# Earlier load and bias of the residual input for the last GNN layer, with new staging buffers and moved b4 correction matmuls

A Trainium2 kernel in raw Bass, reviewed for correctness before it was run.

## The reference

~~~python
import numpy as np
import jax
import jax.numpy as jnp
def _softmax(x, axis=-1):
    return jax.nn.softmax(x, axis=axis)
def _gelu(x):
    return jax.nn.gelu(x, approximate=True)
def _silu(x):
    return jax.nn.silu(x)
def _sigmoid(x):
    return jax.nn.sigmoid(x)
def _layernorm(x, axis=-1, eps=1e-05):
    m = jnp.mean(x, axis=axis, keepdims=True)
    v = jnp.var(x, axis=axis, keepdims=True)
    return (x - m) / jnp.sqrt(v + eps)
def _scatter_add(tgt, idx, src, axis=0):
    return tgt.at[idx].add(src)
def _segment_sum(src, seg, n):
    return jax.ops.segment_sum(src, seg, n)
kernel_name = 'mk_gnn_ffn_d2_gnn_r32_607958'
def setup_inputs(seed: int=0):
    np.random.seed(seed)
    _w = jnp.asarray
    def _rec_inputs():
        import jax
        import jax.numpy as jnp
        _gk = jax.random.key(seed)
        x = -0.0003713 + 1 * jax.random.normal(jax.random.fold_in(_gk, 1), (3125, 256), jnp.float32)
        src = jax.random.randint(jax.random.fold_in(_gk, 2), (50000,), 0, 3125, jnp.int32)
        dst = jnp.minimum((3125 * jax.random.uniform(jax.random.fold_in(_gk, 3), (50000,)) ** 2.0).astype(jnp.int32), 99999)
        _o = jnp.argsort(dst, stable=True)
        src = src[_o]
        dst = dst[_o]
        return (x, src, dst)
    x, src, dst = _rec_inputs()
    def _L0_gnn_setup():
        import jax, jax.numpy as jnp
        import numpy as np
        BN_EPS = 1e-05
        CHANNELS = [256, 512, 1024, 512, 256]
        def _bn(h, gamma, beta):
            m = h.mean(axis=0)
            v = h.var(axis=0)
            return gamma * (h - m) * jax.lax.rsqrt(v + BN_EPS) + beta
        key = jax.random.key(seed)
        N, E = (50000, 25000)
        ks = jax.random.split(key, 16)
        inp = {'x': jax.random.normal(ks[0], (N, CHANNELS[0]), dtype=jnp.float32), 'edge_index': jax.random.randint(ks[1], (2, E), 0, N, dtype=jnp.int32), 'eps': jnp.float32(0.1)}
        for i in range(4):
            cin, cout = (CHANNELS[i], CHANNELS[i + 1])
            inp[f'W{i + 1}'] = jax.random.normal(ks[2 + 3 * i], (cin, cout), dtype=jnp.float32) * (1.0 / np.sqrt(cin))
            inp[f'b{i + 1}'] = jnp.zeros((cout,), dtype=jnp.float32)
            if i < 3:
                inp[f'g{i + 1}'] = jnp.ones((cout,), dtype=jnp.float32)
                inp[f'beta{i + 1}'] = jnp.zeros((cout,), dtype=jnp.float32)
        return inp
    _L0_gnn_all = _L0_gnn_setup()
    _L0_gnn_in = {k: v for k, v in _L0_gnn_all.items() if k in ('eps', 'W1', 'b1', 'g1', 'beta1', 'W2', 'b2', 'g2', 'beta2', 'W3', 'b3', 'g3', 'beta3', 'W4', 'b4')}
    del _L0_gnn_all
    def _L0_ffn_setup():
        import jax, jax.numpy as jnp
        import numpy as np
        N_EXPERTS = 8
        TOP_K = 2
        key = jax.random.key(seed)
        ks = jax.random.split(key, 5)
        B, T, C, E, H = (8, 64, 256, 8, 682)
        scale = 1.0 / np.sqrt(C)
        return {'x': jax.random.normal(ks[0], (B, T, C), dtype=jnp.float32), 'router_w': jax.random.normal(ks[1], (E, C), dtype=jnp.float32) * scale, 'w1': jax.random.normal(ks[2], (E, H, C), dtype=jnp.float32) * scale, 'w2': jax.random.normal(ks[3], (E, C, H), dtype=jnp.float32) * (1.0 / np.sqrt(H)), 'w3': jax.random.normal(ks[4], (E, H, C), dtype=jnp.float32) * scale}
    _L0_ffn_all = _L0_ffn_setup()
    _L0_ffn_in = {k: v for k, v in _L0_ffn_all.items() if k in ('router_w', 'w1', 'w2', 'w3')}
    del _L0_ffn_all
    def _L1_gnn_setup():
        import jax, jax.numpy as jnp
        import numpy as np
        N_NODES = 50000
        N_EDGES = 50000
        IN_DIM, OUT_DIM, N_HEADS = (256, 64, 4)
        EPS = 1e-12
        key = jax.random.key(seed)
        k1, k2, k3, k4, k5 = jax.random.split(key, 5)
        h = jax.random.normal(k1, (N_NODES, IN_DIM), dtype=jnp.float32)
        edge_index = jax.random.randint(k2, (2, N_EDGES), 0, N_NODES, dtype=jnp.int32)
        W = jax.random.normal(k3, (IN_DIM, OUT_DIM), dtype=jnp.float32) * 0.05
        Wl = jax.random.normal(k4, (N_HEADS, OUT_DIM), dtype=jnp.float32) * 0.05
        Wr = jax.random.normal(k5, (N_HEADS, OUT_DIM), dtype=jnp.float32) * 0.05
        b = jnp.zeros((OUT_DIM,), dtype=jnp.float32)
        return {'h': h, 'W': W, 'Wl': Wl, 'Wr': Wr, 'b': b, 'edge_index': edge_index}
    _L1_gnn_all = _L1_gnn_setup()
    _L1_gnn_in = {k: v for k, v in _L1_gnn_all.items() if k in ('W', 'Wl', 'Wr', 'b')}
    del _L1_gnn_all
    def _L1_ffn_setup():
        import jax, jax.numpy as jnp
        import numpy as np
        B, S, D = (8, 128, 256)
        H = 4 * D
        CAPACITY = 0.5
        key = jax.random.key(seed)
        ks = jax.random.split(key, 6)
        x = jax.random.normal(ks[0], (B, S, D), dtype=jnp.float32)
        attention_mask = jnp.zeros((B, 1, 1, S), dtype=jnp.float32)
        wr = jax.random.normal(ks[1], (D, 1), dtype=jnp.float32) * 0.02
        br = jnp.zeros((1,), dtype=jnp.float32)
        w1 = jax.random.normal(ks[2], (D, H), dtype=jnp.float32) * 0.02
        b1 = jnp.zeros((H,), dtype=jnp.float32)
        w2 = jax.random.normal(ks[3], (H, D), dtype=jnp.float32) * 0.02
        b2 = jnp.zeros((D,), dtype=jnp.float32)
        return {'x': x, 'attention_mask': attention_mask, 'wr': wr, 'br': br, 'w1': w1, 'b1': b1, 'w2': w2, 'b2': b2}
    _L1_ffn_all = _L1_ffn_setup()
    _L1_ffn_in = {k: v for k, v in _L1_ffn_all.items() if k in ('attention_mask', 'wr', 'br', 'w1', 'b1', 'w2', 'b2')}
    del _L1_ffn_all
    return {'x': x, 'src': src, 'dst': dst, 'L0_gnn_eps': _L0_gnn_in['eps'], 'L0_gnn_W1': _L0_gnn_in['W1'], 'L0_gnn_b1': _L0_gnn_in['b1'], 'L0_gnn_g1': _L0_gnn_in['g1'], 'L0_gnn_beta1': _L0_gnn_in['beta1'], 'L0_gnn_W2': _L0_gnn_in['W2'], 'L0_gnn_b2': _L0_gnn_in['b2'], 'L0_gnn_g2': _L0_gnn_in['g2'], 'L0_gnn_beta2': _L0_gnn_in['beta2'], 'L0_gnn_W3': _L0_gnn_in['W3'], 'L0_gnn_b3': _L0_gnn_in['b3'], 'L0_gnn_g3': _L0_gnn_in['g3'], 'L0_gnn_beta3': _L0_gnn_in['beta3'], 'L0_gnn_W4': _L0_gnn_in['W4'], 'L0_gnn_b4': _L0_gnn_in['b4'], 'L0_ffn_router_w': _L0_ffn_in['router_w'], 'L0_ffn_w1': _L0_ffn_in['w1'], 'L0_ffn_w2': _L0_ffn_in['w2'], 'L0_ffn_w3': _L0_ffn_in['w3'], 'L1_gnn_W': _L1_gnn_in['W'], 'L1_gnn_Wl': _L1_gnn_in['Wl'], 'L1_gnn_Wr': _L1_gnn_in['Wr'], 'L1_gnn_b': _L1_gnn_in['b'], 'L1_ffn_attention_mask': _L1_ffn_in['attention_mask'], 'L1_ffn_wr': _L1_ffn_in['wr'], 'L1_ffn_br': _L1_ffn_in['br'], 'L1_ffn_w1': _L1_ffn_in['w1'], 'L1_ffn_b1': _L1_ffn_in['b1'], 'L1_ffn_w2': _L1_ffn_in['w2'], 'L1_ffn_b2': _L1_ffn_in['b2']}
def reference(x, src, dst, L0_gnn_eps, L0_gnn_W1, L0_gnn_b1, L0_gnn_g1, L0_gnn_beta1, L0_gnn_W2, L0_gnn_b2, L0_gnn_g2, L0_gnn_beta2, L0_gnn_W3, L0_gnn_b3, L0_gnn_g3, L0_gnn_beta3, L0_gnn_W4, L0_gnn_b4, L0_ffn_router_w, L0_ffn_w1, L0_ffn_w2, L0_ffn_w3, L1_gnn_W, L1_gnn_Wl, L1_gnn_Wr, L1_gnn_b, L1_ffn_attention_mask, L1_ffn_wr, L1_ffn_br, L1_ffn_w1, L1_ffn_b1, L1_ffn_w2, L1_ffn_b2):
    import jax
    import jax.numpy as jnp
    def _L0_gnn_ref(x, edge_index, eps, W1, b1, g1, beta1, W2, b2, g2, beta2, W3, b3, g3, beta3, W4, b4):
        import jax, jax.numpy as jnp
        import numpy as np
        BN_EPS = 1e-05
        CHANNELS = [256, 512, 1024, 512, 256]
        def _bn(h, gamma, beta):
            m = h.mean(axis=0)
            v = h.var(axis=0)
            return gamma * (h - m) * jax.lax.rsqrt(v + BN_EPS) + beta
        src, dst = (edge_index[0], edge_index[1])
        agg = jax.ops.segment_sum(x[src], dst, num_segments=x.shape[0])
        h = (1.0 + eps) * x + agg
        h = jax.nn.elu(_bn(h @ W1 + b1, g1, beta1))
        h = jax.nn.elu(_bn(h @ W2 + b2, g2, beta2))
        h = jax.nn.elu(_bn(h @ W3 + b3, g3, beta3))
        return h @ W4 + b4
    def _L0_ffn_ref(x, router_w, w1, w2, w3):
        import jax, jax.numpy as jnp
        import numpy as np
        N_EXPERTS = 8
        TOP_K = 2
        B, T, C = x.shape
        flat = x.reshape(-1, C)
        logits = flat @ router_w.T
        probs = jax.nn.softmax(logits, axis=-1)
        topk_probs, topk_idx = jax.lax.top_k(probs, TOP_K)
        topk_probs = topk_probs / (jnp.sum(topk_probs, axis=-1, keepdims=True) + 1e-09)
        onehot = jax.nn.one_hot(topk_idx, N_EXPERTS, dtype=flat.dtype)
        gates = jnp.einsum('nk,nke->ne', topk_probs, onehot)
        h1 = jnp.einsum('nc,ehc->neh', flat, w1)
        h3 = jnp.einsum('nc,ehc->neh', flat, w3)
        h = jax.nn.silu(h1) * h3
        y = jnp.einsum('neh,ech->nec', h, w2)
        out = jnp.einsum('ne,nec->nc', gates, y)
        return out.reshape(B, T, C)
    def _L1_gnn_ref(h, W, Wl, Wr, b, edge_index):
        import jax, jax.numpy as jnp
        import numpy as np
        N_NODES = 50000
        N_EDGES = 50000
        IN_DIM, OUT_DIM, N_HEADS = (256, 64, 4)
        EPS = 1e-12
        N = h.shape[0]
        H = Wl.shape[0]
        x = h @ W
        el = x @ Wl.T
        er = x @ Wr.T
        src, dst = (edge_index[0], edge_index[1])
        e = el[src] + er[dst]
        e = jnp.exp(jax.nn.leaky_relu(e, negative_slope=0.2))
        rowsum = jax.ops.segment_sum(e, src, num_segments=N)
        w = e / jnp.maximum(rowsum, EPS)[src]
        heads = [jax.ops.segment_sum(w[:, hd:hd + 1] * x[dst], src, num_segments=N) for hd in range(H)]
        out = jnp.stack(heads, axis=1)
        out = jax.nn.elu(out + b)
        return out.reshape(N, H * x.shape[1])
    def _L1_ffn_ref(x, attention_mask, wr, br, w1, b1, w2, b2):
        import jax, jax.numpy as jnp
        import numpy as np
        B, S, D = (8, 128, 256)
        H = 4 * D
        CAPACITY = 0.5
        b, s, d = x.shape
        weights = (jnp.einsum('bsd,do->bso', x, wr) + br)[..., 0]
        k = max(1, int(CAPACITY * s))
        kk = k - 1 if k > 1 else 1
        _, idx = jax.lax.top_k(weights, k)
        sel_idx = idx[:, :kk]
        sel = jnp.take_along_axis(x, sel_idx[:, :, None], axis=1)
        h = jax.nn.gelu(jnp.einsum('bkd,dh->bkh', sel, w1) + b1)
        y = jnp.einsum('bkh,hd->bkd', h, w2) + b2
        w_sel = jnp.take_along_axis(weights, sel_idx, axis=1)
        y = y * w_sel[..., None]
        batch_idx = jnp.arange(b)[:, None]
        processed = jnp.zeros_like(x).at[batch_idx, sel_idx].set(y)
        return processed + x
    edge_index = jnp.stack([src, dst])
    x = x + _L0_gnn_ref(_layernorm(x, axis=-1), edge_index, L0_gnn_eps, L0_gnn_W1, L0_gnn_b1, L0_gnn_g1, L0_gnn_beta1, L0_gnn_W2, L0_gnn_b2, L0_gnn_g2, L0_gnn_beta2, L0_gnn_W3, L0_gnn_b3, L0_gnn_g3, L0_gnn_beta3, L0_gnn_W4, L0_gnn_b4)
    x = x + _L0_ffn_ref(_layernorm(x, axis=-1)[None], L0_ffn_router_w, L0_ffn_w1, L0_ffn_w2, L0_ffn_w3)[0]
    x = x + _L1_gnn_ref(_layernorm(x, axis=-1), L1_gnn_W, L1_gnn_Wl, L1_gnn_Wr, L1_gnn_b, edge_index)
    x = x + _L1_ffn_ref(_layernorm(x, axis=-1)[None], L1_ffn_attention_mask, L1_ffn_wr, L1_ffn_br, L1_ffn_w1, L1_ffn_b1, L1_ffn_w2, L1_ffn_b2)[0]
    return x
_drawn_inputs = setup_inputs
def setup_inputs(seed=0):
    import zlib
    import numpy as np
    out = dict(_drawn_inputs(seed))
    spreads = {'L0_gnn_b1': (0.0, 0.8),
     'L0_gnn_g1': (1.0, 0.2),
     'L0_gnn_beta1': (0.0, 0.1),
     'L0_gnn_b2': (0.0, 0.8),
     'L0_gnn_g2': (1.0, 0.2),
     'L0_gnn_beta2': (0.0, 0.1),
     'L0_gnn_b3': (0.0, 0.8),
     'L0_gnn_g3': (1.0, 0.2),
     'L0_gnn_beta3': (0.0, 0.1),
     'L0_gnn_b4': (0.0, 0.1),
     'L1_gnn_b': (0.0, 0.1),
     'L1_ffn_b1': (0.0, 0.8),
     'L1_ffn_b2': (0.0, 0.694)}
    factors = {'L1_gnn_Wl': 5.433, 'L1_ffn_wr': 4.362, 'L1_ffn_w1': 4.805, 'L1_ffn_w2': 4.501}
    for name, (base, spread) in spreads.items():
        noise = np.random.default_rng([zlib.crc32(name.encode()), seed]).standard_normal(out[name].shape)
        drawn = base * np.exp(spread * noise) if base else spread * noise
        out[name] = jnp.asarray(drawn.astype(out[name].dtype))
    for name, factor in factors.items():
        out[name] = (out[name] * factor).astype(out[name].dtype)
    return out
~~~

## The kernel before

This version passed the check below.

Parts that the change does not touch are left out, as marked.

~~~python
from contextlib import ExitStack
import concourse.bass as bass
from concourse import mybir
F32 = mybir.dt.float32
F16 = mybir.dt.float16
I32 = mybir.dt.int32
U32 = mybir.dt.uint32
ALU = mybir.AluOpType
ACT = mybir.ActivationFunctionType
AX_X = mybir.AxisListType.X
RMAX = bass.bass_isa.ReduceOp.max
N = 3125
D = 256
E = 50000
PB = 125
NB = N // PB
ET = 128
TPR = 8
HT = TPR // 2
R1 = -(-E // (ET * TPR))
T1 = R1 * TPR
R3 = (T1 * ET + NB * (ET - 1)) // ET // TPR
T3 = R3 * TPR
WIN = 128
X = 8
K2 = 2
HM = 6
HP = HM * 128
HR = 682
HC = (HP // 2, HR - HP // 2)
KP = [128] * (HM - 1) + [HR - (HM - 1) * 128]
T2 = (K2 * N + X * 127) // 128
XS = 256.0
WS = 1024.0
HS = 64.0
NACC = N + WIN
NH, OD = 4, 64
RW = NH + OD + 1
FH = 1024
LN_EPS = 1e-5
BN_EPS = 1e-5
MAGIC = 1.5 * 2.0 ** 23
assert T3 * ET >= T1 * ET + NB * (ET - 1) - ET + 1 and NB * PB == N
VECTORS = [f"L0_gnn_{v}{l}" for v in ("b", "g", "beta") for l in (1, 2, 3)]
# ... lines 45 to 62 left out
def program(nc, a, out):
    with ExitStack() as ctx:
        taken = []
        def sem(name):
            taken.append(nc.alloc_semaphore(name))
# ... lines 68 to 72 left out
        def psum(name, shape, dt=F32):
            return ctx.enter_context(nc.psum_tensor(name, shape, dt))
        KB = 1024
        BASE = 16512
        def at(name, offset, shape, dt=F32):
            return nc.alloc_sbuf_tensor_at(name, shape, dt, offset=BASE + offset)
        def dram(name, shape, dt=F32):
            return nc.dram_tensor(name, shape, dt, kind="Internal").ap()
# ... lines 81 to 102 left out
        VAT = (0, 1, 3, 4)
# ... lines 104 to 126 left out
        G = at("G", o, [128, TPR, D]); o += 8192
# ... lines 128 to 172 left out
        GRP = [(q, min(4, NB - q)) for q in range(0, NB, 4)]
        with ExitStack() as p1:
            psT = [[p1.enter_context(nc.psum_tensor(f"psT{h}{i}", [128, 4 * PB], F32)) for i in range(2)] for h in range(2)]
            psA = [p1.enter_context(nc.psum_tensor(f"psA{i}", [128, 2, 2, WIN], F32)) for i in range(4)]
# ... lines 177 to 179 left out
            CH = NB // 5
            SPLIT = ((0, 112), (112, PB))
# ... lines 182 to 184 left out
            def _(sp):
                sp.dma_start(dst_i[:, :], a["dst"]).then_inc(s_edges, 16)
                sp.dma_start(src_i[:, :], a["src"]).then_inc(s_edges, 16)
                for c in range(5):
                    for lo, hi in SPLIT:
                        sp.dma_start(x[lo:hi, CH * c:CH * (c + 1), :],
                                     a["x"].rearrange("(b p) d -> p b d", p=PB)[lo:hi, CH * c:CH * (c + 1), :]).then_inc(s_x[c], 16)
                    if c == 0:
                        sp.dma_start(eps1[:, :], a["L0_gnn_eps"].partition_broadcast(128)).then_inc(s_eps, 16)
                for c in range(5):
                    sp.wait_ge(s_xn, CH * (c + 1))
                    for lo, hi in SPLIT:
                        sp.dma_start(xn_d.rearrange("(b p) d -> p b d", p=PB)[lo:hi, CH * c:CH * (c + 1), :],
                                     x[lo:hi, CH * c:CH * (c + 1), :]).then_inc(s_xnst, 16)
                    if c < 4:
                        piece(sp, c)
# ... lines 201 to 241 left out
            def _(act):
                def half(n):
                    act.wait_ge(s_wst[n], 16)
                    nc.scalar.activation(pieces[n][1][0], staged(n), ACT.Copy, scale=WS).then_inc(s_whi, 1)
                for c in range(5):
                    cs = slice(CH * c, CH * (c + 1))
# ... lines 248 to 262 left out
            def _(dve):
# ... lines 264 to 338 left out
                with loop(nc, dve, 0, nw) as w:
# ... lines 340 to 347 left out
                    def round_(g, rank):
                        it = w * R1 + g
                        if rank:
                            nc.vector.tensor_scalar(same[:, bass.ds(g, 1), :].rearrange("p a t -> p (a t)"), kb[:, :],
                                                    iota[:, bass.ds(g, 1)], None, ALU.is_equal).then_inc(s_rank, 1)
                        at_ = registers(nc, dve, base_i[0:1, bass.ds(g * TPR, TPR)], N)
                        dve.wait_ge(s_slots, it * TPR + TPR)
                        one_hots(1, g * TPR + HT)
                        for i in range(TPR):
# ... lines 357 to 363 left out
                            if rank and i in (1, 3, 5):
                                r = (w * NB + g) * 4
                                flat = same[:, bass.ds(g, 1), :].rearrange("p a t -> p (a t)")
                                dve.wait_ge(s_rank, r + i // 2 + 1)
                                if i == 1:
                                    nc.vector.tensor_tensor_scan(scan_ps, flat, flat, 0.0, ALU.add, ALU.max).then_inc(s_rank, 1)
                                elif i == 3:
                                    nc.vector.tensor_copy(held[:, bass.ds(g, 1)], scan_ps[:, T1 - 1:T1])
                                    nc.vector.tensor_tensor(before_[:, :], flat, scan_ps, ALU.mult).then_inc(s_rank, 1)
                                else:
                                    dve.wait_ge(s_rank0, w + 1)
                                    nc.vector.tensor_tensor(rank_ps, before_[:, :], rank_ps, ALU.add).then_inc(s_rank, 1)
# ... lines 376 to 382 left out
            def _(pe):
# ... lines 384 to 396 left out
                with loop(nc, pe, 0, nw) as w:
                    with loop(nc, pe, 0, R1) as g:
                        it = w * R1 + g
                        for i in range(TPR):
                            pe.wait_ge(s_gat[i], it * 16 + 16)
                            if i % HT == 0:
                                if i == 0:
                                    pe.wait_ge(s_oh[0], it + w + 1)
                                else:
                                    pe.wait_ge(s_oh[1], it + 1)
                            if i % 2 == 0:
                                pe.wait_ge(s_banks, it * TPR + i + 2)
                            for h in range(2):
                                last = nc.tensor.matmul(psA[i // 2][:, i % 2, h, :], G[:, i, 128 * h:128 * (h + 1)],
                                                        oh[:, i, :], start=True, stop=True)
                            last.then_inc(s_slots, 1)
        z2 = at("z2", 6 * KB, [128, 8, N])
        z1 = at("z1", 104 * KB, [128, 4, N])
        eb = at("eb", 198 * KB, [128, 2, 500])
        yb = at("yb", 202 * KB, [128, 2, 500])
        bst2 = at("bst2", 206 * KB + 192, [128, 8, 7, 6])
        mv2 = at("mv2", 206 * KB + 1536, [128, 8, 2])
        cf = at("cf", 206 * KB + 1600, [128, 3, 8])
        x2 = at("x2", 6 * KB, [PB, NB, D])
        b4 = at("b4", 33 * KB, [PB, D])
        ones16 = at("ones16", 1 * KB + 4800, [128, 128], F16)
        pos_i = at("pos_i", 96 * KB, [128, T1], I32)
        row_i = at("row_i", 98 * KB, [128, T1], I32)
        gr = at("gr", 102 * KB, [128, 4, NB])
        gr_i = at("gr_i", 102 * KB + 512, [128, 2, NB], I32)
        behind = at("behind", 101 * KB, [T3 // HT, HT, NB])
        blk_i = at("blk_i", 101 * KB + 512, [T3 // HT, HT], I32)
        posd = at("posd", 1 * KB + 3136, [128, T1], I32)
        EDGES_EARLY = 224
        PER_TILE = (T1 - EDGES_EARLY) // T2
        assert EDGES_EARLY + PER_TILE * T2 == T1
        blk_d = dram("blk_d", (1, T3), I32)
# ... lines 434 to 446 left out
        s_cf = sem("s_cf")
        s_mm = [sem(f"s_mm{l}") for l in range(4)]
        s_ev = [sem(f"s_ev{l}") for l in range(4)]
        s_e = [None] + [sem(f"s_e{l}") for l in range(1, 4)]
        s_u = [None] + [sem(f"s_u{l}") for l in range(1, 4)]
        s_hi = [None] + [sem(f"s_hi{l}") for l in range(1, 4)]
        s_h = [None] + [sem(f"s_h{l}") for l in range(1, 4)]
        s_y = [None] + [sem(f"s_y{l}") for l in range(1, 4)]
        s_st = sem("s_st")
        s_xr = sem("s_xr")
        s_b4 = sem("s_b4")
        s_b4c = sem("s_b4c")
        s_ones16 = sem("s_ones16")
        PIECES = 6
        PW = HP * 2
        we = at("we", 57 * KB, [128, X * PIECES * PW], F16)
        raw = at("raw", 63 * KB, [128, X * PIECES, HP])
        s_raw = [sem(f"s_raw{e}") for e in range(X)]
        s_last = sem("s_last")
        s_ex = sem("s_ex")
        EARLY = (0, 1, 5, 6)
        def load_expert(sp, e):
            for j, name in enumerate(("w1", "w3")):
                sp.dma_start(raw[:, e * PIECES + 2 * j:e * PIECES + 2 * j + 2, 0:HR],
                             a["L0_ffn_" + name][e].rearrange("(k p) h -> p k h", p=128)).then_inc(s_raw[e], 16)
            for j in range(2):
                if e == X - 1 and j == 1:
                    sp.wait_ge(s_ex, 1)
                sp.dma_start(raw[:, e * PIECES + 4 + j, :].rearrange("p (k c) -> p k c", c=D),
                             a["L0_ffn_w2"][e].rearrange("(k p) c -> p k c", p=128)[:, 3 * j:3 * j + 3, :]).then_inc(
                                 s_raw[e] if e < X - 1 or j == 0 else s_last, 16)
        ZIN = [accT, z1, z2, z1]
        ZOUT = [z1, z2, z1, None]
        KR = [2, 4, 8, 4]
        MR = [4, 8, 4, 2]
        CW, CN = 4 * PB, 6
        with ExitStack() as p2:
            psZ = [p2.enter_context(nc.psum_tensor(f"psZ{i}", [128, 500], F32)) for i in range(4)]
            psR = p2.enter_context(nc.psum_tensor("psR", [128, 512], F32))
            psO = [p2.enter_context(nc.psum_tensor(f"psO{i}", [PB, 2, D], F32)) for i in range(2)]
            block = p2.enter_context(nc.Block())
            def halves(l, k, c0, w):
                f = ZIN[l][:, k, :].bitcast(F16)
                return f[:, bass.ds(c0 * 2, w)], f[:, bass.ds(c0 * 2 + w, w)]
            def record(pool, t):
                pool.indirect_dma_start(
                    out=rec_d.rearrange("p (t r) -> (p t) r", r=2),
                    out_offset=bass.IndirectOffsetOnAxis(ap=posd[:, t:t + 1], axis=0),
                    in_=rec[:, t, :], in_offset=None).then_inc(s_sc[t % 2], 16)
            @block.sync
            def _(sp):
                sp.wait_ge(s_zero, 1)
                sp.dma_start(xs_d.rearrange("(t p) d -> p t d", p=128),
                             zero[:, :].unsqueeze(1).to_broadcast([128, T2, D])).then_inc(s_zst, 16)
                sp.wait_ge(s_blk, 1)
                sp.dma_start(blk_d.rearrange("o (p j) -> (o p) j", j=HT), blk_i[:, :]).then_inc(s_blkst, 16)
                sp.wait_ge(s_mm[2], 4 * 7)
                sp.dma_start(x2[:, :, :], a["x"].rearrange("(b p) d -> p b d", p=PB)).then_inc(s_xr, 16)
                sp.dma_start(b4[:, :], a["L0_gnn_b4"].partition_broadcast(PB)).then_inc(s_b4, 16)
                sp.wait_ge(s_blkst, 16)
                sp.wait_ge(s_zst, 16)
                for e in EARLY:
                    load_expert(sp, e)
            @block.gpsimd
            def _(pool):
                ch = Chain(pool, s_c2[0])
                nc.gpsimd.memset(zero[:, :], 0.0).then_inc(s_zero, 1)
                pool.wait_ge(s_recst, 16)
                pool.wait_ge(s_pos, 1)
                for t in range(EDGES_EARLY):
                    record(pool, t)
            def rows_of(l, m):
                k, n = KR[l], MR[l]
                return [r for r in range(k) if r * n // k == m] if k >= n else ([m * k // n] if m * k % n == 0 else [])
            @block.scalar
            def _(act):
                act.wait_ge(s_vec, 16 * 9)
                def evac(l, m, c, w):
                    wait_apart(act, s_mm[l], c * MR[l] + m + 1, s_tick[0])
                    nc.scalar.activation(ZOUT[l][:, m, bass.ds(c * CW, w)], psZ[m % 4][:, 0:w], ACT.Identity,
                                         bias=vec[:, 0, 4 * VAT[l] + m:4 * VAT[l] + m + 1],
                                         scale=1.0 if l == 0 else 1.0 / (WS * HS)).then_inc(s_ev[l], 1)
                def row(l, k, c, w):
                    r = c * KR[l] + k
                    zin = ZIN[l][:, k, bass.ds(c * CW, w)]
                    wait_apart(act, s_u[l], r + 1, s_tick[0])
                    nc.scalar.activation(eb[:, k % 2, 0:w], zin, ACT.Exp, bias=cf[:, 1, k:k + 1],
# ... lines 534 to 537 left out
                def layer(l):
# ... lines 539 to 547 left out
                    if l:
# ... lines 549 to 551 left out
                        for k in range(KR[l]):
                            row(l, k, 0, CW)
                    with loop(nc, act, 0, CN - 1) as c:
                        chunk(c, CW, CW)
                    chunk(CN - 1, CW, PB)
                    chunk(CN, PB, 0)
                for l in range(4):
                    layer(l)
            @block.vector
            def _(dve):
                ch = Chain(dve, s_c2[1])
                dve.wait_ge(s_cnt, 1)
                ch.step(nc.vector.tensor_scalar(gr_i[:, 0, :], psR[:, 32:32 + NB], ET - 1.0, None, ALU.add))
                ch.step(nc.vector.tensor_scalar(gr_i[:, 1, :], gr_i[:, 0, :], 7, None, ALU.arith_shift_right))
                ch.step(nc.vector.tensor_copy(gr[:, 0, :], gr_i[:, 1, :]))
                ch.step(nc.vector.tensor_tensor_scan(gr[:, 1, :], gr[:, 0, :], gr[:, 0, :], 0.0, ALU.add, ALU.max))
                ch.step(nc.vector.tensor_tensor(gr[:, 3, :], gr[:, 1, :], gr[:, 0, :], ALU.subtract))
                ch.step(nc.vector.tensor_scalar(gr[:, 3, :], gr[:, 3, :], float(ET), -1.0, ALU.mult, ALU.add))
                ch.step(nc.vector.tensor_tensor(gr[:, 2, :], gr[:, 3, :], psR[:, 0:NB], ALU.add))
                dve.wait_ge(s_k2, 1)
                PT = T3 // HT
                ch.step(nc.vector.tensor_tensor(behind[:, :, :], iotaT[:, :].unsqueeze(2).to_broadcast([PT, HT, NB]),
                                                gr[0:PT, 1, :].unsqueeze(1).to_broadcast([PT, HT, NB]), ALU.is_ge))
                ch.step(nc.vector.tensor_reduce(iotaT[:, :], behind[:, :, :], AX_X, ALU.add))
                nc.vector.tensor_scalar(blk_i[:, :], iotaT[:, :], NB - 1.0, None, ALU.min).then_inc(s_blk, 1)
                dve.wait_ge(s_ranked, 1)
                dve.sem_inc(s_off, 1)
                def offsets(k):
                    dve.wait_ge(s_off, k + 1)
                    nc.vector.scalar_tensor_tensor(
                        pos[:, :], same[:, bass.ds(k, 1), :].rearrange("p a t -> p (a t)"), gr[:, 2, bass.ds(k, 1)],
                        pos[:, :], ALU.mult, ALU.add).then_inc(s_off, 1)
                def places():
                    dve.wait_ge(s_off, NB + 1)
                    ch.step(nc.vector.tensor_copy(pos_i[:, :], pos[:, :]))
                    nc.vector.tensor_scalar(row_i[:, :], pos_i[:, :], ET - 1, None, ALU.bitwise_and)
                    ch.step(nc.vector.tensor_scalar(pos_i[:, :], pos_i[:, :], 7, None, ALU.arith_shift_right))
                    nc.vector.scalar_tensor_tensor(posd[:, :], row_i[:, :], float(T3), pos_i[:, :], ALU.mult, ALU.add).then_inc(s_pos, 1)
                def stats(l, m, c, ci, w):
                    wait_apart(dve, s_ev[l], c * MR[l] + m + 5, s_tick[1])
                    if isinstance(ci, int):
                        o_ = bst2[:, m, ci, :]
                    else:
                        o_ = bst2[:, m, bass.ds(ci, 1), :].rearrange("p a s -> p (a s)")
                    nc.vector.bn_stats(o_, ZOUT[l][:, m, bass.ds(c * CW, w)]).then_inc(s_st, 1)
                def rows(l, ks, c, w):
                    for k in ks:
# ... lines 599 to 603 left out
                    for k in ks:
                        dve.wait_ge(s_u[l], c * KR[l] + k + 3)
                        nc.vector.tensor_scalar(halves(l, k, c * CW, w)[0], yb[:, k % 2, 0:w], HS, None,
                                                ALU.mult).then_inc(s_hi[l], 1)
                    for k in ks:
                        hi, lo = halves(l, k, c * CW, w)
                        dve.wait_ge(s_hi[l], c * KR[l] + k + 1)
                        nc.vector.scalar_tensor_tensor(lo, yb[:, k % 2, 0:w], HS, hi, ALU.mult, ALU.subtract).then_inc(s_h[l], 1)
                def out_blocks(m, c, w):
                    n = 2 if w == CW else (1 if m == 0 else 0)
                    if n:
                        dve.wait_ge(s_mm[3], c * 2 + m + 1)
                        xs = x2[:, bass.ds(c * 4 + 2 * m, n), :]
                        nc.vector.scalar_tensor_tensor(xs, psO[m][:, 0:n, :], 1.0 / (WS * HS), xs,
                                                       ALU.mult, ALU.add).then_inc(s_ev[3], 1)
                def layer(l):
                    def chunk(c, w, nw):
                        for m in range(MR[l]):
                            if nw and l:
                                rows(l, rows_of(l, m), c + 1, nw)
                            if l < 3:
                                stats(l, m, c, c, w)
                            else:
                                out_blocks(m, c, w)
                    if l:
                        n, v = KR[l], 4 * VAT[l - 1]
                        dve.wait_ge(s_st, 7 * sum(MR[:l]))
                        if l == 3:
                            nc.vector.memset(ones16[:, :], 1.0).then_inc(s_ones16, 1)
                        for k in range(n):
                            ch.mark(nc.vector.bn_aggr(mv2[:, k, :], bst2[:, k, :, :].rearrange("p c s -> p (c s)")))
                        dve.wait_ge(ch.sem, ch.n)
                        nc.vector.tensor_scalar(mv2[:, 0:n, 1], mv2[:, 0:n, 1], BN_EPS, None, ALU.add).then_inc(s_sq, 1)
                        dve.wait_ge(s_sd, l)
                        ch.step(nc.vector.reciprocal(cf[:, 0, 0:n], mv2[:, 0:n, 1]))
                        ch.step(nc.vector.tensor_tensor(cf[:, 0, 0:n], cf[:, 0, 0:n], vec[:, 1, v:v + n], ALU.mult))
                        ch.step(nc.vector.tensor_tensor(cf[:, 1, 0:n], cf[:, 0, 0:n], mv2[:, 0:n, 0], ALU.mult))
                        ch.step(nc.vector.tensor_tensor(cf[:, 1, 0:n], vec[:, 2, v:v + n], cf[:, 1, 0:n], ALU.subtract))
                        nc.vector.tensor_scalar(cf[:, 2, 0:n], cf[:, 1, 0:n], 1.0, None, ALU.add).then_inc(s_cf, 1)
                        dve.wait_ge(s_cf, l)
                        for k in range(0, n, 2):
                            rows(l, (k, k + 1), 0, CW)
                    if l == 3:
                        dve.wait_ge(s_b4, 16)
                        dve.wait_ge(s_b4c, 1)
                        ch.step(nc.vector.scalar_tensor_tensor(b4[:, :], psR[0:PB, 0:D], -1.0 / WS, b4[:, :], ALU.mult, ALU.add))
                        dve.wait_ge(s_xr, 16)
                        ch.step(nc.vector.tensor_tensor(x2[:, :, :], x2[:, :, :], b4[:, :].unsqueeze(1).to_broadcast([PB, NB, D]), ALU.add))
                    with loop(nc, dve, 0, CN - 1) as c:
                        if l == 0:
                            for j in range(NB // (CN - 1)):
                                offsets(c * (NB // (CN - 1)) + j)
                        chunk(c, CW, CW)
                    if l == 0:
                        places()
                    chunk(CN - 1, CW, PB)
                    chunk(CN, PB, 0)
                for l in range(4):
                    layer(l)
            @block.tensor
            def _(pe):
                pe.wait_ge(s_k2, 1)
                pe.wait_ge(s_ranked, 1)
                nc.tensor.matmul(psR[:, 0:NB], later[:, :], held[:, :], start=True, stop=True)
                nc.tensor.matmul(psR[:, 32:32 + NB], ones[:, :], held[:, :], start=True, stop=True).then_inc(s_cnt, 1)
                pe.wait_ge(s_w1, 16)
                pe.wait_ge(s_wlo, len(pieces))
                W = [None, W2, W3]
                for l in range(1, 3):
# ... lines 673 to 676 left out
                def chunk(l, c, w):
                    for m in range(MR[l]):
                        pe.wait_ge(s_ev[l], c * MR[l] + m + 1)
                        ms = slice(128 * m, 128 * (m + 1))
                        if l == 0:
                            for k in range(2):
                                last = nc.tensor.matmul(psZ[m % 4][:, 0:w], W1[:, k, ms], accT[:, k, bass.ds(c * CW, w)],
                                                        start=(k == 0), stop=(k == 1))
                        else:
                            terms = [(sw, sh, k) for k in range(KR[l]) for sw, sh in ((0, 0), (0, 1), (1, 0))]
                            for n, (sw, sh, k) in enumerate(terms):
                                if m == 0 and n % 3 == 0:
                                    pe.wait_ge(s_h[l], c * KR[l] + k + 3)
                                last = nc.tensor.matmul(psZ[m % 4][:, 0:w], W[l][:, sw, k, ms], halves(l, k, c * CW, w)[sh],
                                                        start=(n == 0), stop=(n == len(terms) - 1))
                        last.then_inc(s_mm[l], 1)
                def last_layer(c, w):
                    for m in range(2):
                        n = 2 if w == CW else (1 if m == 0 else 0)
                        if not n:
                            continue
                        wait_apart(pe, s_ev[3], c * 2 + m + 1, s_tick[2])
                        terms = [(sw, sh, k) for k in range(4) for sh, sw in ((0, 0), (0, 1), (1, 0))]
                        for j in range(n):
                            for i, (sw, sh, k) in enumerate(terms):
                                if m == 0 and j == 0 and i % 3 == 0:
                                    wait_apart(pe, s_h[3], c * KR[3] + k + 3, s_tick[2])
                                f = ZIN[3][:, k, :].bitcast(F16)
                                hx = f[:, bass.ds(c * (2 * CW) + sh * w + (2 * m + j) * PB, PB)]
                                last = nc.tensor.matmul(psO[m][:, j, :], hx, W4[:, sw, k, :], start=(i == 0),
                                                        stop=(i == len(terms) - 1))
                        last.then_inc(s_mm[3], 1)
                for l in range(4):
                    if l < 3:
                        pe.sem_inc(s_ev[l], 4)
                        with loop(nc, pe, 0, CN) as c:
                            chunk(l, c, CW)
                        chunk(l, CN, PB)
                    else:
                        pe.wait_ge(s_ones16, 1)
                        for i in range(8):
                            last = nc.tensor.matmul(psR[0:PB, 0:D], ones16[:, 0:PB], W4[:, i // 4, i % 4, :],
                                                    start=(i == 0), stop=(i == 7))
                        last.then_inc(s_b4c, 1)
                        pe.sem_inc(s_ev[3], 2)
                        with loop(nc, pe, 0, CN) as c:
                            last_layer(c, CW)
                        last_layer(CN, PB)
        xn2 = at("xn2", 31 * KB, [PB, NB, D])
        later3 = at("later3", 56 * KB, [128, PB])
        ones3 = at("ones3", 56 * KB + 512, [128, PB])
        M = at("M", 57 * KB, [PB, NB * K2, X])
        T = at("T", 57 * KB + 1600, [PB, NB * K2, X])
        top = at("top", 57 * KB + 3200, [PB, NB, X])
        topi = at("topi", 57 * KB + 4000, [PB, NB, X], U32)
        o = 204 * KB
# ... lines 733 to 744 left out
        o = 31 * KB
        xs = at("xs", o, [128, 2, D]); o += 2048
        xh = at("xh", o, [128, 2, 2, D], F16); o += 2048
        sl = at("sl", o, [128, 2, HP // 2]); o += 3072
# ... lines 749 to 772 left out
        s_xh = sem("s_xh")
        s_xl = sem("s_xl")
        s_up = sem("s_up")
        s_sl = sem("s_sl")
# ... lines 777 to 783 left out
        with ExitStack() as p3:
            psTx = p3.enter_context(nc.psum_tensor("psTx", [128, 2, 128], F32))
            psHT = [p3.enter_context(nc.psum_tensor(f"psHT{i}", [128, HP // 2], F32)) for i in range(2)]
            psT3 = [psTx, psHT[0][:, 0:256].rearrange("p (k t) -> p k t", k=2)]
            psL = psHT[1][0:PB, 0:NB * X].rearrange("p (b e) -> p b e", e=X)
            psH = [p3.enter_context(nc.psum_tensor(f"psH{i}", [128, HP // 2], F32)) for i in range(4)]
            psY = p3.enter_context(nc.psum_tensor("psY", [128, D], F32))
            block = p3.enter_context(nc.Block())
            HX = NB * K2 * X // 2
            HQ = HP // 2
# ... lines 794 to 798 left out
            def _(sp):
# ... lines 800 to 804 left out
                def load(t, i):
                    sp.dma_start(xs[:, i, :], xs_d[bass.ds(t * 128, 128), :]).then_inc(s_xs[i], 16)
                load(0, 0)
                load(1, 1)
# ... lines 809 to 839 left out
            def _(act):
# ... lines 841 to 852 left out
                for n in range(X * PIECES):
                    act.wait_ge(s_raw[n // PIECES], 64 if n < (X - 1) * PIECES else 48)
                    if n == X * PIECES - 1:
                        act.wait_ge(s_last, 16)
                    if n >= 2:
                        act.wait_ge(s_elo, n - 1)
                    nc.scalar.activation(dst_half(n, 0), raw[:, n, 0:cols(n)], ACT.Copy, scale=WS).then_inc(s_ehi, 1)
                def halves_x(t, i):
                    act.wait_ge(s_xsT, t + 1)
                    act.wait_ge(s_up, 2 * t + 2)
                    nc.scalar.activation(xh[:, i, 0, :], psTx[:, :, :], ACT.Copy, scale=XS).then_inc(s_xh, 1)
                def silu(t, q, first=False):
                    act.wait_ge(s_up, 4 + 2 * t + q + 1)
                    if not first:
                        act.wait_ge(s_hv, 2 * t + q - 1)
                    nc.scalar.activation(sl[:, q, 0:HC[q]], psH[q][:, 0:HC[q]], ACT.Silu, scale=1.0 / (XS * WS)).then_inc(s_sl, 1)
                def halves_h(t, i):
                    for q in range(2):
# ... lines 871 to 873 left out
                def result(t, i, stored):
                    act.wait_ge(s_dn, 2 + t + 1)
                    if stored is not None:
                        act.wait_ge(s_yst[i], stored * 16)
                    nc.scalar.activation(yv[:, i, :], psY[:, :], ACT.Copy, scale=1.0 / (WS * HS)).then_inc(s_yv, 1)
                def step(t, i, stored):
                    halves_x(t + 1, 1 - i)
# ... lines 881 to 901 left out
            def _(dve):
# ... lines 903 to 929 left out
                nc.vector.tensor_tensor(M[:, :, :], gf.unsqueeze(2).to_broadcast([PB, NB * K2, X]),
                                        iota[0:PB, 0:X].unsqueeze(1).to_broadcast([PB, NB * K2, X]), ALU.is_equal).then_inc(s_M, 1)
                dve.wait_ge(s_gxe, 1)
                dve.wait_ge(s_M, 1)
# ... lines 934 to 971 left out
                def halves_x(t, i):
                    dve.wait_ge(s_xh, t + 1)
                    nc.vector.scalar_tensor_tensor(xh[:, i, 1, :], psTx[:, :, :].rearrange("p k t -> p (k t)"), XS,
                                                   xh[:, i, 0, :], ALU.mult, ALU.subtract).then_inc(s_xl, 1)
                def hidden(t, i, q):
                    dve.wait_ge(s_sl, 2 * t + q + 1)
# ... lines 978 to 1004 left out
            def _(pe):
# ... lines 1006 to 1037 left out
                def turn(t, i, loads):
                    pe.wait_ge(s_xs[i], 16 * loads)
                    if not isinstance(t, int) or t:
                        pe.wait_ge(s_xl, t)
                    for k in range(2):
                        last = nc.tensor.transpose(psTx[:, k, :], xs[:, i, 128 * k:128 * (k + 1)], ident[:, :])
                    last.then_inc(s_xsT, 1)
                def up(t, i, e, q):
                    pe.wait_ge(s_xl, t + 1)
                    if not isinstance(t, int) or t:
                        wait_apart(pe, s_hv, 2 * t + q - 1, s_tick[2])
# ... lines 1049 to 1126 left out
        VW = OD + 1
# ... lines 1128 to 1169 left out
        with ExitStack() as p4:
            psT4 = [p4.enter_context(nc.psum_tensor(f"psT4{i}", [128, 2, 128], F32)) for i in range(2)]
            psX = [p4.enter_context(nc.psum_tensor(f"psX{i}", [128, NH + OD + NH], F32)) for i in range(2)]
            psW = p4.enter_context(nc.psum_tensor("psW", [128, 2, 2 * NH], F32))
# ... lines 1174 to 1267 left out
        NS = T3 // HT
        BODY = 4
        with ExitStack() as p5:
            psOT = p5.enter_context(nc.psum_tensor("psOT", [PB, HT * 128], F32))
            psE = p5.enter_context(nc.psum_tensor("psE", [128, HT, NH], F32))
            psP = p5.enter_context(nc.psum_tensor("psP", [128, 2, HT, NH], F32))
            iota_ps = p5.enter_context(nc.psum_tensor("iota_ps", [128, PB], F32))
            zz, pp = psP[:, 0, :, :], psP[:, 1, :, :]
            psS = [p5.enter_context(nc.psum_tensor(f"psS{i}", [PB, NH * VW], F32)) for i in range(HT)]
# ... lines 1277 to 1288 left out
            def _(act):
# ... lines 1290 to 1301 left out
                for n in range(-3, BODY):
                    step(n, n % BODY)
                    if n == 0:
                        act.wait_ge(s_fraw, 32)
                        for n, f in enumerate((f1, f2)):
                            nc.scalar.activation(f[:, 0, :, :].rearrange("p k n -> p (k n)"), fraw[:, n, :], ACT.Copy,
                                                 scale=WS).then_inc(s_fhi, 1)
                with loop(nc, act, 1, NS // BODY - 1) as g:
                    for s in range(BODY):
# ... lines 1311 to 1314 left out
            def _(dve):
# ... lines 1316 to 1340 left out
                def weigh(n, s):
                    dve.wait_ge(s_p, n + 1)
                    dve.wait_ge(s_sct, n + 3)
                    nc.vector.tensor_tensor(
                        vv[:, s % 2, :, :].rearrange("p j (h f) -> p j h f", h=NH),
                        g3[:, s, :, NH:RW].unsqueeze(2).to_broadcast([128, HT, NH, VW]),
                        pp.unsqueeze(3).to_broadcast([128, HT, NH, VW]), ALU.mult).then_inc(s_V, 1)
                def accumulate(n, s, at_, tiles=range(HT)):
                    for j in tiles:
# ... lines 1350 to 1437 left out
        UP = 4
# ... lines 1439 to 1456 left out
        KEPT = max(1, N // 2) - 1
# ... lines 1458 to 1482 left out
        FM = FH // 128
        CB = 4
        CHUNKS = [(b, min(CB, NB - b)) for b in range(0, NB, CB)]
        LAST = CHUNKS[-1][0], NB
        with ExitStack() as p6:
            psT6 = [p6.enter_context(nc.psum_tensor(f"psT6{i}", [128, 2, 128], F32)) for i in range(2)]
            psU = [p6.enter_context(nc.psum_tensor(f"psU{i}", [128, CB * PB], F32)) for i in range(UP)]
            psD = [p6.enter_context(nc.psum_tensor(f"psD{i}", [PB, D], F32)) for i in range(2)]
            block = p6.enter_context(nc.Block())
            @block.sync
            def _(sp):
                sp.dma_start(bgb[:, :], a["L1_gnn_b"].partition_broadcast(PB)).then_inc(s_b6, 16)
                sp.dma_start(wrb[:, :], a["L1_ffn_wr"].partition_broadcast(PB)).then_inc(s_b6, 16)
                sp.dma_start(brb[:, :], a["L1_ffn_br"].partition_broadcast(PB)).then_inc(s_b6, 16)
                sp.dma_start(b2b[:, :], a["L1_ffn_b2"].partition_broadcast(PB)).then_inc(s_b6, 16)
                sp.dma_start(bf1[:, :], a["L1_ffn_b1"]).then_inc(s_b6, 16)
                sp.wait_ge(s_wv, 1)
                with nc.allow_non_contiguous_dma(reason="one weight of a node"):
                    sp.dma_start(w_d.rearrange("o (b p) -> p (o b)", p=PB), wv[:, :]).then_inc(s_wd, 16)
                sp.wait_ge(s_wd, 16)
                sp.dma_start(wb[:, :], w_d[0, :].partition_broadcast(PB)).then_inc(s_wbl, 16)
                ov = out[0].rearrange("(b p) d -> p b d", p=PB)
                for b0, n in CHUNKS:
# ... lines 1506 to 1509 left out
            def _(pool):
# ... lines 1511 to 1515 left out
                for c in range(5):
                    pool.wait_ge(s_om, c + 1)
                    o_ = og[:, 5 * c:5 * c + 5, :].rearrange("p b (h f) -> p (b h) f", h=NH)
                    nc.gpsimd.tensor_tensor(o_, o_, bgb[:, :].unsqueeze(1).to_broadcast([PB, 5 * NH, OD]), ALU.add).then_inc(s_og, 1)
                for c in range(5):
                    pool.wait_ge(s_n6, 5 * c + 5)
                    cs = slice(5 * c, 5 * c + 5)
                    nc.gpsimd.tensor_tensor(x2[:, cs, :], x2[:, cs, :], xn4[:, cs, :], ALU.add).then_inc(s_x6, 1)
            @block.scalar
            def _(act):
# ... lines 1526 to 1539 left out
                for c, (b0, nb) in enumerate(CHUNKS):
                    w = nb * PB
                    for m in range(FM):
# ... lines 1543 to 1545 left out
                        nc.scalar.activation(gl[:, n % UP, 0:w], psU[n % UP][:, 0:w], ACT.Gelu_apprx_tanh,
                                             bias=bf1[:, m:m + 1], scale=1.0 / (XS * WS)).then_inc(s_gl, 1)
                        act.wait_ge(s_gl, n + 1)
                        if c >= 2 and m == 0:
                            act.wait_ge(s_fd, CHUNKS[c - 2][0] + CHUNKS[c - 2][1])
                        nc.scalar.activation(fh[:, c % 2, 0, m, 0:w], gl[:, n % UP, 0:w], ACT.Copy, scale=HS).then_inc(s_gh, 1)
                        n += 1
            @block.vector
            def _(dve):
# ... lines 1555 to 1559 left out
                for c in range(5):
                    hs = slice(5 * c * NH, 5 * (c + 1) * NH)
                    nc.vector.tensor_tensor(og[:, 5 * c:5 * c + 5, :].rearrange("p b (h f) -> p (b h) f", h=NH), v[:, hs, 0:OD],
                                            den[:, hs].unsqueeze(2).to_broadcast([PB, 5 * NH, OD]), ALU.mult).then_inc(s_om, 1)
                def halves_x(b):
                    dve.wait_ge(s_th, b + 1)
# ... lines 1566 to 1659 left out
def kernel(**inputs):
# ... lines 1661 to 1665 left out
    for name, v in [*inputs.items(), ("L1_gnn_WT", np.asarray(inputs["L1_gnn_W"]).T)]:
# ... lines 1667 to 1684 left out
        args[name] = nc.dram_tensor("in_" + name, v.shape, mybir.dt.from_np(v.dtype), kind="ExternalInput").ap()
    outs = [nc.dram_tensor("out_0", (N, D), F32, kind="ExternalOutput").ap()]
# ... lines 1687 to 1690 left out
~~~

## The change

The change takes the residual load and the b4 bias add off the critical path at the start of layer 3. Node features go into two staging buffers, `xa` (blocks 0 to 19) and `xb` (blocks 20 to 23), in space that is dead once layer 1's matmuls end, and only the last block is still loaded straight into `x2`. The b4 correction matmuls move to the start of layer 1 and the bias is added piece by piece inside layer 2's loop. Layer 3 then biases only the last block, combines `psO` with the already biased blocks and writes `x2`.

~~~diff
--- before.py
+++ after.py
@@ -417,9 +417,12 @@
         bst2 = at("bst2", 206 * KB + 192, [128, 8, 7, 6])
         mv2 = at("mv2", 206 * KB + 1536, [128, 8, 2])
         cf = at("cf", 206 * KB + 1600, [128, 3, 8])
         x2 = at("x2", 6 * KB, [PB, NB, D])
-        b4 = at("b4", 33 * KB, [PB, D])
+        NA = 4 * (NB // (4 + 1))
+        xa = at("xa", 104 * KB + 50016, [PB, NA, D])
+        b4 = at("b4", 104 * KB + 50016 + NA * KB, [PB, D])
+        xb = at("xb", 190 * KB, [PB, NB - 1 - NA, D])
         ones16 = at("ones16", 1 * KB + 4800, [128, 128], F16)
         pos_i = at("pos_i", 96 * KB, [128, T1], I32)
         row_i = at("row_i", 98 * KB, [128, T1], I32)
         gr = at("gr", 102 * KB, [128, 4, NB])
@@ -455,8 +458,10 @@
         s_st = sem("s_st")
         s_xr = sem("s_xr")
         s_b4 = sem("s_b4")
         s_b4c = sem("s_b4c")
+        s_xl = sem("s_xl4")
+        s_xbd = sem("s_xbd")
         s_ones16 = sem("s_ones16")
         PIECES = 6
         PW = HP * 2
         we = at("we", 57 * KB, [128, X * PIECES * PW], F16)
@@ -499,13 +504,18 @@
                 sp.dma_start(xs_d.rearrange("(t p) d -> p t d", p=128),
                              zero[:, :].unsqueeze(1).to_broadcast([128, T2, D])).then_inc(s_zst, 16)
                 sp.wait_ge(s_blk, 1)
                 sp.dma_start(blk_d.rearrange("o (p j) -> (o p) j", j=HT), blk_i[:, :]).then_inc(s_blkst, 16)
-                sp.wait_ge(s_mm[2], 4 * 7)
-                sp.dma_start(x2[:, :, :], a["x"].rearrange("(b p) d -> p b d", p=PB)).then_inc(s_xr, 16)
-                sp.dma_start(b4[:, :], a["L0_gnn_b4"].partition_broadcast(PB)).then_inc(s_b4, 16)
                 sp.wait_ge(s_blkst, 16)
                 sp.wait_ge(s_zst, 16)
+                xd = a["x"].rearrange("(b p) d -> p b d", p=PB)
+                sp.wait_ge(s_mm[1], 8 * 7)
+                sp.dma_start(b4[:, :], a["L0_gnn_b4"].partition_broadcast(PB)).then_inc(s_b4, 16)
+                for lo, hi in SPLIT:
+                    sp.dma_start(xa[lo:hi, :, :], xd[lo:hi, 0:NA, :]).then_inc(s_xr, 16)
+                    sp.dma_start(xb[lo:hi, :, :], xd[lo:hi, NA:NB - 1, :]).then_inc(s_xr, 16)
+                sp.wait_ge(s_mm[2], 4 * 7)
+                sp.dma_start(x2[:, NB - 1, :], xd[:, NB - 1, :]).then_inc(s_xl, 16)
                 for e in EARLY:
                     load_expert(sp, e)
             @block.gpsimd
             def _(pool):
@@ -573,8 +583,9 @@
                 ch.step(nc.vector.tensor_tensor(behind[:, :, :], iotaT[:, :].unsqueeze(2).to_broadcast([PT, HT, NB]),
                                                 gr[0:PT, 1, :].unsqueeze(1).to_broadcast([PT, HT, NB]), ALU.is_ge))
                 ch.step(nc.vector.tensor_reduce(iotaT[:, :], behind[:, :, :], AX_X, ALU.add))
                 nc.vector.tensor_scalar(blk_i[:, :], iotaT[:, :], NB - 1.0, None, ALU.min).then_inc(s_blk, 1)
+                nc.vector.memset(ones16[:, :], 1.0).then_inc(s_ones16, 1)
                 dve.wait_ge(s_ranked, 1)
                 dve.sem_inc(s_off, 1)
                 def offsets(k):
                     dve.wait_ge(s_off, k + 1)
@@ -612,11 +623,19 @@
                 def out_blocks(m, c, w):
                     n = 2 if w == CW else (1 if m == 0 else 0)
                     if n:
                         dve.wait_ge(s_mm[3], c * 2 + m + 1)
-                        xs = x2[:, bass.ds(c * 4 + 2 * m, n), :]
-                        nc.vector.scalar_tensor_tensor(xs, psO[m][:, 0:n, :], 1.0 / (WS * HS), xs,
+                        into = x2[:, bass.ds(c * 4 + 2 * m, n), :]
+                        if not isinstance(c, int):
+                            was = xa[:, bass.ds(c * 4 + 2 * m, n), :]
+                        elif c * 4 < NB - 1:
+                            was = xb[:, c * 4 + 2 * m - NA:c * 4 + 2 * m - NA + n, :]
+                        else:
+                            was = into
+                        nc.vector.scalar_tensor_tensor(into, psO[m][:, 0:n, :], 1.0 / (WS * HS), was,
                                                        ALU.mult, ALU.add).then_inc(s_ev[3], 1)
+                def biased(blocks, n):
+                    nc.vector.tensor_tensor(blocks, blocks, b4[:, :].unsqueeze(1).to_broadcast([PB, n, D]), ALU.add).then_inc(s_xbd, 1)
                 def layer(l):
                     def chunk(c, w, nw):
                         for m in range(MR[l]):
                             if nw and l:
@@ -627,10 +646,8 @@
                                 out_blocks(m, c, w)
                     if l:
                         n, v = KR[l], 4 * VAT[l - 1]
                         dve.wait_ge(s_st, 7 * sum(MR[:l]))
-                        if l == 3:
-                            nc.vector.memset(ones16[:, :], 1.0).then_inc(s_ones16, 1)
                         for k in range(n):
                             ch.mark(nc.vector.bn_aggr(mv2[:, k, :], bst2[:, k, :, :].rearrange("p c s -> p (c s)")))
                         dve.wait_ge(ch.sem, ch.n)
                         nc.vector.tensor_scalar(mv2[:, 0:n, 1], mv2[:, 0:n, 1], BN_EPS, None, ALU.add).then_inc(s_sq, 1)
@@ -642,22 +659,30 @@
                         nc.vector.tensor_scalar(cf[:, 2, 0:n], cf[:, 1, 0:n], 1.0, None, ALU.add).then_inc(s_cf, 1)
                         dve.wait_ge(s_cf, l)
                         for k in range(0, n, 2):
                             rows(l, (k, k + 1), 0, CW)
-                    if l == 3:
+                    if l == 2:
                         dve.wait_ge(s_b4, 16)
                         dve.wait_ge(s_b4c, 1)
                         ch.step(nc.vector.scalar_tensor_tensor(b4[:, :], psR[0:PB, 0:D], -1.0 / WS, b4[:, :], ALU.mult, ALU.add))
-                        dve.wait_ge(s_xr, 16)
-                        ch.step(nc.vector.tensor_tensor(x2[:, :, :], x2[:, :, :], b4[:, :].unsqueeze(1).to_broadcast([PB, NB, D]), ALU.add))
+                    if l == 3:
+                        dve.wait_ge(s_xbd, CN)
+                        dve.wait_ge(s_xl, 16)
+                        biased(x2[:, NB - 1:NB, :], 1)
+                        dve.wait_ge(s_xbd, CN + 1)
                     with loop(nc, dve, 0, CN - 1) as c:
                         if l == 0:
                             for j in range(NB // (CN - 1)):
                                 offsets(c * (NB // (CN - 1)) + j)
                         chunk(c, CW, CW)
+                        if l == 2:
+                            dve.wait_ge(s_xr, 64)
+                            biased(xa[:, bass.ds(c * (NA // (CN - 1)), NA // (CN - 1)), :], NA // (CN - 1))
                     if l == 0:
                         places()
                     chunk(CN - 1, CW, PB)
+                    if l == 2:
+                        biased(xb[:, :, :], NB - 1 - NA)
                     chunk(CN, PB, 0)
                 for l in range(4):
                     layer(l)
             @block.tensor
@@ -707,18 +732,19 @@
                                                         stop=(i == len(terms) - 1))
                         last.then_inc(s_mm[3], 1)
                 for l in range(4):
                     if l < 3:
+                        if l == 1:
+                            pe.wait_ge(s_ones16, 1)
+                            for i in range(8):
+                                last = nc.tensor.matmul(psR[0:PB, 0:D], ones16[:, 0:PB], W4[:, i // 4, i % 4, :],
+                                                        start=(i == 0), stop=(i == 7))
+                            last.then_inc(s_b4c, 1)
                         pe.sem_inc(s_ev[l], 4)
                         with loop(nc, pe, 0, CN) as c:
                             chunk(l, c, CW)
                         chunk(l, CN, PB)
                     else:
-                        pe.wait_ge(s_ones16, 1)
-                        for i in range(8):
-                            last = nc.tensor.matmul(psR[0:PB, 0:D], ones16[:, 0:PB], W4[:, i // 4, i % 4, :],
-                                                    start=(i == 0), stop=(i == 7))
-                        last.then_inc(s_b4c, 1)
                         pe.sem_inc(s_ev[3], 2)
                         with loop(nc, pe, 0, CN) as c:
                             last_layer(c, CW)
                         last_layer(CN, PB)
~~~

## The check

The check is the build for the chip, then a run in the instruction-level simulator with its race detector on. The run must end, and the outputs must be finite and agree with the reference within bounds. The ways it can end:

A. it passes
B. a data race: two accesses to the same memory (SBUF, PSUM or DRAM) that nothing orders, a PSUM bank conflict among them
C. a semaphore race: a wait that different increments can meet, or an increment or clear that is not ordered with a wait and can change what the wait sees
D. deadlock or hang: instructions wait on each other for ever, whether the build finds the cycle, the simulator stops, or the run times out
E. NaN or inf turns up in an output or on the way
F. wrong values: finite, but they differ from the reference by more than the check allows
G. a read of memory that was never written or still holds another tile's data, or an access out of bounds
H. the build refuses the kernel: no space, an operand or instruction that the hardware rules do not allow, or a check of the builder such as low-precision accumulation
I. the chip stops the program with an error

## The review, before the run

Byte ranges come first, because the change places new buffers by hand. Offsets are relative to `BASE`.

- `z2` is 6 KB to 103.7 KB, and `z1` is 104 KB to 152.83 KB.
- `NA = 4 * (25 // 5) = 20`. `xa` starts at 104 KB + 50016 = 156512 and takes 20 blocks of 1024 bytes, to 176992.
- `b4` is 176992 to 178016.
- `xb` is 194560 to 198656 (190 to 194 KB), below `eb` at 198 KB.
- `raw` starts at 63 KB = 64512 with 48 pieces of 3072 bytes, so one expert takes 18432 bytes.
- Expert 0 starts at 64512 and expert 1 ends at 101376. Expert 5 is 156672 to 175104, expert 6 is 175104 to 193536, and expert 7 is 193536 to 211968.

**Least trusted place: the early expert loads against `xa` and `b4`.** `EARLY = (0, 1, 5, 6)` is unchanged. After `sp.wait_ge(s_mm[2], 4 * 7)` and the small `x2[:, NB - 1, :]` load, SP runs `for e in EARLY: load_expert(sp, e)`. `load_expert` waits only when `e == X - 1`, which is not in `EARLY`.

Expert 5 writes into blocks 0 to 18 of `xa`, from byte 160 of block 0 to byte 160 of block 18. Expert 6 writes into the rest of `xa` and most of `b4`. In the old version the region 153 to 189 KB held nothing layer 3 needed, so those two experts could go early.

Now layer 3 reads `was = xa[:, bass.ds(c * 4 + 2 * m, n), :]` in all five loop trips. Each read waits for `s_mm[3] >= c * 2 + m + 1`, which can only come after layer 2's matmuls. SP's only gate is the end of those same matmuls. Neither `s_ev[3]` nor `s_xbd` is waited on by SP, so nothing orders the expert DMA after the `xa` reads.

`biased(x2[:, NB - 1:NB, :], 1)` in layer 3 also reads `b4` with no order against expert 6. The timing makes this a real overwrite: experts 0 and 1 are about 2.2 MB each, so expert 5 lands some 12 µs or more after the gate. Layer 3 still has 25 blocks of 12 matmuls to run. Without a detector the residual would hold expert weights.

**Loads into the staging space.** The SP gate `s_mm[1] >= 8 * 7` is eight row tiles times seven chunks, so layer 1 is complete and layer 0 before it. The left-out layout lines are not visible.

**Counts.**
- `s_xr` gets four DMAs of 16, and the wait is 64.
- `s_xbd` gets five loop trips plus `xb`, which is 6 = `CN`. The last block makes 7 = `CN + 1`.
- `s_b4`, `s_b4c`, `s_ones16` and the new `s_xl` have one producer each.

**Deadlock.** DVE waits for `s_b4` in layer 2, after `s_st` shows layer 1 finished. SP's gate is met by then, and `s_blk` and `s_zst` come early. No cycle was found.

**psR.** The correction matmuls now overwrite `psR` at the start of layer 1. The count reads in `gr` are chained steps that precede the `ones16` memset, and PE waits for `s_ones16`. DVE reads the result after `s_b4c`. This is safe.

**Indices.** Loop trips reach `xa` blocks 0 to 19. `c = 5` gives `xb` blocks 0 to 3, and `c = 6` uses `into`, which is block 24. `biased` covers four blocks per trip for five trips. All are in range.

**x2.** It lies over `z2`, which is dead when `s_mm[2]` is complete. Output writes follow `s_mm[3]`, so they are ordered.

**Names.** `s_xl` is bound again in the next phase, after this block is built, and the semaphore name differs.

**Numerics.** The bias formula is the same and only its place changes.

Chances: A 5%, B 84%, C 2%, D 1%, E 1%, F 4%, G 1%, H 2%, I 0%.

Forecast: B

## The result

The version read memory that it had not written, or went out of bounds.

~~~text
RuntimeError: Attempt to read data for sbuf tensor xa_2496 (id: 54) accessed memory that's potentially conflicting with
  - raw_2509 (line 78, 
~~~

## The repair

A later version passed the same check. Against the failing version:

~~~diff
--- before.py
+++ after.py
@@ -463,19 +463,19 @@
         s_xbd = sem("s_xbd")
         s_ones16 = sem("s_ones16")
         PIECES = 6
         PW = HP * 2
         we = at("we", 57 * KB, [128, X * PIECES * PW], F16)
         raw = at("raw", 63 * KB, [128, X * PIECES, HP])
         s_raw = [sem(f"s_raw{e}") for e in range(X)]
         s_last = sem("s_last")
         s_ex = sem("s_ex")
-        EARLY = (0, 1, 5, 6)
+        EARLY = (0, 1)
         def load_expert(sp, e):
             for j, name in enumerate(("w1", "w3")):
                 sp.dma_start(raw[:, e * PIECES + 2 * j:e * PIECES + 2 * j + 2, 0:HR],
                              a["L0_ffn_" + name][e].rearrange("(k p) h -> p k h", p=128)).then_inc(s_raw[e], 16)
             for j in range(2):
                 if e == X - 1 and j == 1:
                     sp.wait_ge(s_ex, 1)
                 sp.dma_start(raw[:, e * PIECES + 4 + j, :].rearrange("p (k c) -> p k c", c=D),
                              a["L0_ffn_w2"][e].rearrange("(k p) c -> p k c", p=128)[:, 3 * j:3 * j + 3, :]).then_inc(
~~~

## Why

The fault is a placement clash between the new staging buffers and an expert load that the change left as it was. The new lines put `xa = at("xa", 104 * KB + 50016, [PB, NA, D])` at offset 156512, and with `NA` = 20 it runs to 176992. `b4` follows, to 178016. `raw = at("raw", 63 * KB, [128, X * PIECES, HP])` starts at 64512 and gives each expert 6 × 3072 = 18432 bytes. Expert 5 therefore lies at 156672 to 175104, wholly inside the byte range of `xa`. Expert 6, at 175104 to 193536, covers the end of `xa` and all of `b4`.

`EARLY = (0, 1, 5, 6)` suited the old layout. In layer 3 `z1` is live at 106496 to 156496, which is where experts 2, 3 and 4 would land, and `eb` and its neighbours sit where expert 7 would land. Experts 5 and 6 fell in the hole between. The change put `xa` 16 bytes after the end of `z1`, in that same hole.

The order of events follows from the gates. SP waits for `sp.wait_ge(s_mm[2], 4 * 7)`, issues the small load of `x2[:, NB - 1, :]`, and goes straight into `for e in EARLY:`. `load_expert` adds a wait only for expert 7.

DVE reads `xa` as `was` in layer 3, after `s_mm[3]`, so after the same layer-2 matmuls. SP waits for nothing that layer 3 produces. The DMA of expert 5 can therefore write over `xa` before the residual has been read.

The four loads counted by `s_xr` fill `xa` and `xb` completely before the first bias add, so `xa` was not left unwritten. The message names `xa_2496` as the tensor being read and `raw_2509` as the conflicting tensor, which fits bytes that passed to `raw` in between.

The `xa` reads inside layer 2 are not the likely ones. The last chunk of layer-2 matmuls needs `s_h[2]` from rows that DVE issues after its last `xa` bias add. The SP gate therefore lies behind those reads.

The repair is one line, `EARLY = (0, 1)`. Those two experts occupy 64512 to 101376. That is clear of `x2` (ending at 31 KB), `z1`, `xa`, `b4` and `xb`, and it overlaps `z2` only after its last use. Within this block nothing writes `raw` over the staging buffers any more, so the line cures the overlap for `xa` and for `b4` alike. The diff has no other changed line. Experts 5 and 6 must then be loaded by code left out above; the passing run shows that this works.

Not settled: the message is cut short, so the instruction, the trip and any further tensors in its list are unknown. The cost in time of loading two experts later was not run.

## On a chip

It could do harm on a chip too: the DMA could put expert weights into `xa` while layer 3 still reads it as the residual, and the result would be wrong values without an error. This rests on the code, which has no wait between the two, and on the Trainium skill's page "DMA: Bandwidth & Descriptors", which says that only the issuing sequencer waits on semaphores before a DMA goes out. How many blocks would be hit depends on timing and was not run.

## The review in hindsight

The review found the cause and chose another letter. It computed the ranges of `raw`, saw that `EARLY = (0, 1, 5, 6)` "is unchanged", and stated that "nothing orders the expert DMA after the `xa` reads". Both the run and the one-line repair agree with that.

The wrong step was from cause to symptom. The review wrote "The timing makes this a real overwrite" and "Without a detector the residual would hold expert weights", yet gave G only 1%. If expert 5 lands before a block of `xa` is read, that read meets bytes which now belong to `raw`, a different tensor at the same address. A check on who owns the bytes then refuses the read, whether or not the race detector would also object. The review took it as by far most likely (84%) that two unordered accesses are reported as a race.

One smaller omission: `biased(xb[:, :, :], NB - 1 - NA)` also reads `b4`. DVE issues it after the rows that let the last layer-2 matmuls run, so it too is unordered against expert 6.

## What to carry to other kernels

When a change puts a buffer into space called dead, list every other tensor allocated over those bytes and find the first write to each, including prefetches for a later phase. A list such as `EARLY` records which bytes were free under the old layout and must be worked out again after any move. Where two differently named tensors share an address and the later writer lands before the last read, this simulator may report a conflicting read and not a race.
